# A change to a kernel

A Trainium2 kernel in raw Bass. Each change is traced through the code before it is run; then its result is given, and at the end why.

## The inputs

From the reference program:

~~~python
kernel_name = 'mk_seq_preln_d1_jaxref_r8_5d24b1'
~~~

The reference program's inputs, by name, type and shape:

~~~text
L0_attn_hidden_states: float32 [2, 1024, 128]
L0_attn_queries: float32 [128, 128]
L0_ffn_ln1_w: float32 [128]
L0_ffn_ln2_w: float32 [128]
L0_ffn_wqkv: float32 [192, 128]
L0_ffn_wo: float32 [128, 128]
L0_ffn_gate_w: float32 [8, 128]
L0_ffn_w13: float32 [8, 512, 128]
L0_ffn_w2: float32 [8, 128, 256]
~~~

## The kernel

This version passes the check below. Parts that the changes do not touch are left out, as marked.

~~~python
import concourse.bass as bass
from concourse import mybir
from contextlib import ExitStack
import itertools
P = 128
B, S, HID = 2, 1024, 128
NH, NKV, HD = 16, 4, 8
REP = NH // NKV
E, FFN = 8, 256
EPS = 1e-5
T = S // P
C2 = 512
NC_ = S // C2
TC = C2 // P
NG = B * NKV
# ... lines 16 to 18 left out
SLOTS = [(c, j) for c in range(NC_) for j in range(TC * (c + 1))]
NS = len(SLOTS)
PERIOD = """
# ... lines 22 to 25 left out
FIRST = """
    s0.2.0 s1.2.0 PLACE s2.0.0 s2.1.0 K0 s3.0.0 K1 s3.1.0 Q0 s4.0.0 t0 Q1 s4.2.1 Q2 s4.1.0 Q3 s5.0.0 V s5.2.1
    s5.1.0 p0.0 s6.0.0 p0.1 s6.0.1 p1.0 s6.1.0 p1.1 s6.1.1 v0 p2 s7.0.0 p3 s7.0.1 v1 s7.1.0 v2 s7.1.1 v3
# ... lines 29 to 68 stand in the diff
        return ("e", ("c", word[2:])) if word[0] == "c" else (word[0], word[2:])
    kind, nos = word[0], tuple(int(x) for x in word[1:].rstrip("-").split("."))
    if kind in "pv":
        return kind, nos[0], nos[1] if len(nos) > 1 else 0, 1 if word[-1] == "-" else 0
    return ("e", (kind,) + nos)
def issued(n, e):
# ... lines 75 to 78 left out
    first, end = {("t", 1): (1, NG + 1), ("o", 0): (1, NG + 1), ("o", 1): (2, NG + 2)}[e]
    return first <= n < end
# ... lines 81 to 87 stand in the diff
    words = [t for t in words if t[0] in "edx" or 0 <= n - t[3] < NG]
# ... lines 89 to 91 left out
def stream(n):
    words = [token(w) for w in EARLY] if n == 0 else work(n - 1) if n <= NG else [("e", ("o", 1))]
    return [t[1] for t in words if t[0] == "e" and issued(n, t[1])]
_ORDER = [(n, e) for n in range(NG + 2) for e in stream(n)]
_INDEX = {x: k for k, x in enumerate(_ORDER)}
STEP_AT = {x[1][1]: k for k, x in enumerate(_ORDER) if x[1][0] == "c"}
TAIL = min(k for k, x in enumerate(_ORDER) if x[0] == NG)
def idx(n, e):
    return _INDEX[n, e]
# ... lines 101 to 104 left out
NPB = 4 * REP
# ... lines 106 to 111 left out
RW, NROW = 64, 3 * HD
M_ROW = RW - 2
# ... lines 114 to 118 left out
DIAG = [j >= TC * c for c, j in SLOTS]
NARROW = [slot_cols(*x)[1] <= C2 // 2 for x in SLOTS]
HEADS = [((0, 2), (1, 3)) if narrow else ((0,), (1,), (2,), (3,)) for narrow in NARROW]
UNIT0 = [sum(len(HEADS[k]) for k in range(s)) for s in range(NS + 1)]
NU = UNIT0[NS]
MASK0 = [sum(DIAG[k] * (1 if NARROW[k] else 2) for k in range(s)) for s in range(NS + 1)]
NMASK = MASK0[NS]
def build_program(nc, x_in, queries, ln1, ln2, wqk, wo_t, gate_t, w13_t, w2_t,
                  cos_q, sin_q, cos_k, sin_k, out):
    F, FR, BF, I32 = mybir.dt.float32, mybir.dt.float32r, mybir.dt.bfloat16, mybir.dt.int32
    ALU, ACT, AX = mybir.AluOpType, mybir.ActivationFunctionType, mybir.AxisListType
    ctx = ExitStack()
    with ctx:
        def sb(name, shape, dt=F, scope=ctx):
            return scope.enter_context(nc.sbuf_tensor(name, shape, dt))
        def sem(name):
            return ctx.enter_context(nc.semaphore(name))
# ... lines 136 to 143 left out
        ot0, h2t0 = sb("ot0", [P, S]), sb("h2t0", [P, S])
        h2x = [[sb(f"h2x{b}{k}", [P, T, RWD]) for k in range(2)] for b in range(B)]
        s_tab = ExitStack()
        cq, sq = sb("cq", [P, S], F, s_tab), sb("sq", [P, S], F, s_tab)
        q_raw, rq_raw = sb("q_raw", [P, S], F, s_tab), sb("rq_raw", [P, S], F, s_tab)
        ck, sk = sb("ck", [64, C2], F, s_tab), sb("sk", [64, C2], F, s_tab)
# ... lines 150 to 156 stand in the diff
        wo_sb = sb("wo_sb", [P, HID])
        gate_sb = sb("gate_sb", [P, E])
# ... lines 159 to 164 stand in the diff
        start_i, start_of = sb("start_i", [P, NT], I32), sb("start_of", [P, NT])
# ... lines 166 to 171 left out
        m_half = sb("m_half", [P, T])
# ... lines 173 to 176 left out
        rms = sb("rms", [P, B * T])
# ... lines 178 to 185 left out
        lg, rest = sb("lg", [P, T, E]), sb("rest", [P, T, E])
# ... lines 187 to 189 left out
        lead, half_t = sb("lead", [P, T]), sb("half_t", [P, T])
        chosen = sb("chosen", [P, T + 1, E], BF)
        rounded, filled = sb("rounded", [P, E]), sb("filled", [P, E])
        filled_of, base = sb("filled_of", [P, E + 1, E]), sb("base", [P, E + 1])
# ... lines 194 to 197 left out
        expert = [sb(f"expert{b}", [1, 32], I32) for b in range(B)]
# ... lines 199 to 222 left out
        pt = sb("pt", [P, NPB, C2], F, s_b)
# ... lines 224 to 227 left out
        ot, h2t = [ot0, sb("ot1", [P, S], F, s_c)], [h2t0, sb("h2t1", [P, S], F, s_c)]
        sb("other_stacks", [P, 4 * S], F, s_c)
        xt = [sb(f"xt{i}", [P, P], F, s_c) for i in range(3)]
        silu = [sb(f"silu{i}", [P, 2 * P], F, s_c) for i in range(2)]
        gg = [sb(f"gg{i}", [P, 2 * P], F, s_c) for i in range(2)]
# ... lines 233 to 236 left out
        sp_ = [ctx.enter_context(nc.psum_tensor(f"sp{i}", [P, 2, C2], F)) for i in range(2)]
        tb = [ctx.enter_context(nc.psum_tensor(f"tb{i}", [P, C2], F)) for i in range(NTB)]
        o_bank = ctx.enter_context(nc.psum_tensor("o_bank", [P, C2], F))
        BK = [sp_[0][:, 0, :], sp_[0][:, 1, :], sp_[1][:, 0, :], sp_[1][:, 1, :],
              tb[0][:, :], tb[1][:, :], tb[2][:, :], o_bank[:, :]]
# ... lines 242 to 271 left out
        filled_in, ld_fill = sem("filled_in"), sem("ld_fill")
        y_n = sem("y_n")
        ld_qk = [sem(f"ld_qk{i}") for i in range(NQ)]
        s_ready, s_free = sem("s_ready"), sem("s_free")
# ... lines 276 to 279 left out
        ld_m = [[sem(f"ld_m{c}{i}") for i in range(2)] for c in range(NC_)]
        t_done = sem("t_done")
        e_done = sem("e_done")
        k_done = sem("k_done")
        pv_done = sem("pv_done")
        o_cp = sem("o_cp")
        c_tr, c_cp = sem("c_tr"), sem("c_cp")
# ... lines 287 to 293 stand in the diff
        c_ch, c_rk, c_pos, c_te, c_w = sem("c_ch"), sem("c_rk"), sem("c_pos"), sem("c_te"), sem("c_w")
        rank_of, cst2 = sem("rank_of"), sem("cst2")
        sent = [sem(f"sent{b}") for b in range(B)]
        ld_rows = [[sem(f"ld_rows{b}{q}") for q in range(len(LOADS))] for b in range(B)]
        p_xt, p_ab, p_gt, p_y = sem("p_xt"), sem("p_ab"), sem("p_gt"), sem("p_y")
        e_xt, e_s, e_g, e_gt, e_y = sem("e_xt"), sem("e_s"), sem("e_g"), sem("e_gt"), sem("e_y")
        back = [sem(f"back{b}") for b in range(B)]
        ld_z = [[sem(f"ld_z{b}{c}") for c in range(NC_)] for b in range(B)]
        d_x, d_add, d_acc = sem("d_x"), sem("d_add"), sem("d_acc")
# ... lines 303 to 305 left out
        x_v = x_in.rearrange("b (t p) d -> b p t d", p=P)
# ... lines 307 to 320 stand in the diff
                                k_scr[:, HD * n:HD * (n + 1), :]).then_inc(done, 16)
# ... lines 322 to 425 left out
        def _(pool):
# ... lines 427 to 463 left out
            for e in range(E):
                pool.memset(rev[:, e:e + 1], float(E - e)).then_inc(rank_of, 1)
            pool.memset(before_bf[:, :], 1.0).then_inc(cst2, 1)
# ... lines 467 to 474 stand in the diff
                               pattern=[[1, E + 1], [-1, E]], channel_multiplier=0).then_inc(cst2, 1)
            pool.tensor_copy(start_of[:, :], start_i[:, :]).then_inc(cst2, 1)
# ... lines 477 to 511 left out
            def aside(n):
                pool.wait_ge(a_tr2, 2 * B)
                for k in range(B * T * n // 4, B * T * (n + 1) // 4):
                    pool.tensor_scalar(y[:, k, :], x[:, k, :], mv[:, k, 0:1],
                                       rstd[:, k // T, 0, k % T:k % T + 1], ALU.subtract, ALU.mult).then_inc(y_n, 1)
            def send(b, i):
                k, t = i % 2, i // 2
                pool.indirect_dma_start(xs_d[b], bass.IndirectOffsetOnAxis(ap=pos[b][:, k, t:t + 1], axis=0),
# ... lines 520 to 530 stand in the diff
                        rotate(1)
# ... lines 532 to 534 left out
                            low_part(i)
# ... lines 536 to 550 stand in the diff
                    for t in range(REP // some):
                        if n + MASK0[s] + t:
                            pool.wait_ge(k_done, NMASK * n + MASK0[s] + t)
                        pool.wait_ge(e_done, NU * n + UNIT0[s] + 2 * t + 2)
                        p0 = (REP * s + some * t) % NPB
                        blk = pt[:, p0:p0 + some, 0:P]
# ... lines 557 to 599 stand in the diff
                bring_back(1, j)
        @block.scalar
        def _(act):
            def copy_t(b, c):
                act.wait_ge(a_tr, 2 * b + c + 1)
                act.copy(ht_a[b][:, C2 * c:C2 * (c + 1)], XA[b][1 + c]).then_inc(a_ht, 1)
# ... lines 606 to 706 left out
            def o_copy(n, c):
                act.wait_ge(pv_done, NS * n + (TC if c == 0 else NS))
# ... lines 709 to 764 stand in the diff
                v = NU * n + UNIT0[s] + k
                act.wait_ge(t_done, v + 1)
                if NS * n + s >= NPB // REP:
                    act.wait_ge(pv_done, NS * n + s - NPB // REP + 1)
                p0 = REP * s % NPB + heads[0]
                src = t_bank(v)[:, 0:w * len(heads)].rearrange("p (k n) -> p k n", k=len(heads))
                act.activation(pt[:, p0:p0 + 2 * len(heads) - 1:2, 0:w], src, ACT.Exp).then_inc(e_done, 1)
            def last_period(n):
                for word in LAST["act"]:
                    if word[0] == "x":
                        s, k = word[1:].split(".")
                        unit(n, int(s), int(k))
                    else:
                        kind, s, part, back = token(word)
                        o_copy(n - back, 0 if s == TC - 1 else 1)
# ... lines 780 to 805 left out
            def turned(i):
# ... lines 807 to 818 stand in the diff
                act.copy(y_out[b][:, j, :], YB[i % 2][:, 0:HID]).then_inc(e_y, 1)
            for b in range(B):
                for j in range(-2, NT + 2):
# ... lines 822 to 828 stand in the diff
                        second("act", STEPS, j)
        @block.vector
        def _(dve):
            steps = [0]
            def link(ins):
                steps[0] += 1
                ins.then_inc(vq, 1)
                dve.wait_ge(vq, steps[0])
# ... lines 837 to 876 left out
            def rotate(n, behind=None):
                X = XA[0]
# ... lines 879 to 920 left out
            def element(n, e):
                what, no = e, idx(n, e)
                src = sp_[slot_of(n, e)]
                dve.wait_ge(s_ready, no + 1)
                if what[0] == "s":
                    i, t, c = what[1:]
                    half, w = mx[:, 1, :, :, :] if i >= TC else mx[:, 0, :, :, :], keys_of(i, c)
                    if c != i // TC:
                        half = mx2[:, :, :, :]
                    if t == 2:
                        both = src[:, :, 0:2 * w].rearrange("p k (t n) -> p k t n", t=2)
                        dve.reduce_max(half[:, :, :, i % TC], both, AX.X).then_inc(s_free, 1)
                    else:
                        dve.reduce_max(half[:, :, t, i % TC], src[:, :, 0:w], AX.X).then_inc(s_free, 1)
                    if e in (scores(n, False)[-1], scores(n, True)[-1]):
                        dve.wait_ge(s_free, no + 1)
                        if i >= TC:
                            dve.tensor_tensor(mx[:, 1, :, :, :], mx[:, 1, :, :, :], mx2[:, :, :, :],
                                              ALU.max).then_inc(mx_in, 1)
                            dve.wait_ge(mx_in, n + 1)
                        negate(n, i // TC)
                elif what[0] == "c":
                    first_batch(what[1], no, src[:, 0, :])
                elif e == ("t", 0):
                    rows(n, 0, src)
                elif e == ("t", 1):
                    rows(n - 1, 1, src)
                elif e == ("o", 0):
                    o_norm(n - 1, 0, src[:, 0, :])
                else:
                    o_norm(n - 2, 1, src[:, 0, :])
            def rows(n, c, src):
                if n:
                    dve.wait_ge(ld_m[c][(n - 1) % 2], 32 * ((n - 1) // 2 + 1))
                dve.tensor_copy(m_rows[c][:, :], src[0:32, 0, 0:P]).then_inc(s_free, 1)
            def o_norm(n, c, bk):
                src = bk.rearrange("p (i h d) -> p i h d", i=TC, h=REP)
                dve.reciprocal(o_rec[c][:, :, :], src[:, :, :, HD]).then_inc(n_rc, 1)
                dve.wait_ge(n_rc, 2 * n + c + 1)
                dst = otok[:, TC * c:TC * (c + 1), n, :].rearrange("p i (h d) -> p i h d", h=REP)
# ... lines 961 to 966 stand in the diff
                    cs = slice(C2 * c, C2 * (c + 1))
                if step[0] == "a":
# ... lines 969 to 980 stand in the diff
                    dve.wait_ge(s_free, no + 1)
            c_steps = [0]
            def c_link(ins):
# ... lines 984 to 1004 stand in the diff
            def ranks(values, greatest):
                c_link(dve.tensor_tensor(key[:, :, :], values, of_token(greatest), ALU.is_equal))
                c_link(dve.tensor_tensor(key[:, :, :], key[:, :, :], rank, ALU.mult))
# ... lines 1008 to 1033 stand in the diff
                every = earlier[:, T, :]
                c_link(dve.tensor_scalar(rounded[:, :], every, (P - 1) / 2, float(P << 23), ALU.add, ALU.add))
                c_link(dve.tensor_scalar(filled[:, :], rounded[:, :], -float(P << 23), None, ALU.add))
                c_link(dve.tensor_tensor(filled_of[:, :, :], under[:, :, :],
                                         filled[:, :].unsqueeze(1).broadcast_to([P, E + 1, E]), ALU.mult))
# ... lines 1039 to 1088 stand in the diff
                    dve.wait_ge(p_y, i - 1)
                dve.tensor_copy(gt[i % 2][:, :], GT[:, 0:2 * P]).then_inc(e_gt, 1)
            def add_up(b, c):
                dve.wait_ge(ld_z[b][c], 32)
                dve.wait_ge(d_x, 2 * b + c + 1)
# ... lines 1094 to 1101 left out
                last.then_inc(d_acc, 1)
# ... lines 1103 to 1113 stand in the diff
                add_up(1, c)
        @block.tensor
        def _(pe):
# ... lines 1117 to 1295 left out
            def first_batch(step, bank):
                if step[0] in "awh":
                    c = int(step[1])
                if step[0] == "a":
                    pe.wait_ge(s_free, idx(NKV + c, ("o", c)) + 1)
# ... lines 1301 to 1303 left out
                elif step[0] == "w":
                    pe.wait_ge(s_free, STEP_AT[f"a{c}"] + 1)
                    for i in range(TC):
                        t = TC * c + i
# ... lines 1308 to 1351 stand in the diff
                earlier = bank[:, 0:(T + 1) * E].rearrange("p (t e) -> p t e", e=E)
                pe.matmul(earlier, before_bf[:, :], chosen[:, :, :], start=True, stop=False)
                for t in range(T):
# ... lines 1355 to 1370 stand in the diff
                    elif item[0] == "p":
# ... lines 1372 to 1377 stand in the diff
                        element(n + 1, item[1])
# ... lines 1379 to 1382 left out
            for word in FIRST:
# ... lines 1384 to 1396 left out
                else:
# ... lines 1398 to 1404 stand in the diff
                i = NT * b + j
# ... lines 1406 to 1417 stand in the diff
                pe.wait_ge(e_g, i + 1)
# ... lines 1419 to 1423 left out
            def down(i, e):
# ... lines 1425 to 1427 left out
                for f in range(2):
                    last = pe.matmul(YB[i % 2][:, 0:HID], gt[i % 2][:, P * f:P * (f + 1)], w2[:, e, f, :],
# ... lines 1430 to 1439 stand in the diff
                    if 0 <= j < NT:
# ... lines 1441 to 1457 left out
    scale = np.float32(HD ** -0.5)
    cq, sq = np.tile(cos * scale, (NH, 1)), np.tile(sin * scale, (NH, 1))
# ... lines 1460 to 1495 left out
~~~

## The check

Each version is built for the chip and then run in the instruction-level simulator with its race detector on. The run must end, and the outputs must be finite and agree with the reference within bounds. A version can fail by a data race, a semaphore race, a deadlock, NaN or inf, wrong values, a read of memory that it has not written, or a refusal by the build. The simulator fills memory that was never written with NaN and refuses most reads of bytes that still belong to an earlier tile.

## Change 1, to the kernel above

~~~diff
--- before.py
+++ after.py
@@ -29,40 +29,42 @@
 """.split()
 EARLY = [w for w in FIRST if w[0].islower()]
 EXTRA = {
-    4: {"s7.0.0": "c.a0", "s5.2.1": "c.a1"},
-    5: {"s1.2.0": "c.w0", "s6.1.0": "c.w1", "p2": "x.sq0", "p3": "x.sq1", "p4.0": "x.sq2", "p4.1": "x.sq3",
-        "p6.0": "x.n0", "p6.1": "x.n1", "p7.0": "x.n2", "p7.1": "x.n3", "s3.1.0": "c.h0", "s7.0.0": "c.h1"},
-    6: {"s2.0.0": "c.l", "s6.1.0": "d.first", "s6.1.1": "d.equal", "s7.1.1": "d.lead", "s2.1.0": "d.rest",
-        "s3.0.0": "d.second", "s5.1.0": "d.sums", "s6.0.1": "c.k", "s4.0.0": "d.rows", "s4.2.1": "d.experts",
-        "p6.0": "x.tanh", "s7.1.0": "d.gates"},
+    4: {"s1.2.0": "c.a0", "s7.1.1": "c.w0", "s4.0.0": "c.a1", "s5.0.0": "c.w1", "p7.0": "x.sq0", "p8.0": "x.sq1",
+        "p9.0": "x.sq2", "p9.1": "x.sq3"},
+    5: {"s1.2.0": "c.h0", "s2.1.0": "c.h1", "s0.2.0": "c.l", "s7.1.0": "d.first", "s7.0.1": "d.equal",
+        "s3.1.0": "d.lead", "s7.0.0": "d.rest", "s6.0.0": "d.second", "s5.2.1": "d.sums"},
+    6: {"s1.2.0": "c.k", "s6.1.0": "d.rows", "s6.1.1": "d.experts", "p5.0": "x.tanh", "s7.1.0": "d.gates"},
 }
-SENDS = 4
+O1_EARLY = 4, "s3.0.0"
+SENDS = 6
 LAST = {
     "pe": """
     p0.0 v10- v11- t1 p0.1 p1.0 p1.1 p2 p3 v0 p4.0 p4.1 v1 p5.0 p5.1 o1 v2 v3 p6.0
-    p6.1 v4 p7.0 v5 o0 p7.1 p8.0 p8.1 p9.0 v6 v7 p9.1 p10 v8 p11 v9 v10 v11
+    p6.1 v4 p7.0 v5 o0 p7.1 p8.0 attn0 p8.1 p9.0 v6 v7 wo0 p9.1 p10 v8 htr0 p11 R v9 v10 logits0 v11
     """.split(),
     "act": """
     x0.0 x0.1 v11- x0.2 x0.3 x1.0 x1.1 x1.2 x1.3 x2.0 x2.1 x3.0 x3.1 x4.0 x4.1 x4.2 x4.3 x5.0 x5.1 x5.2
     x5.3 v3 x6.0 x6.1 x6.2 x6.3 x7.0 x7.1 x7.2 x7.3 x8.0 x8.1 x8.2 x8.3 x9.0 x9.1 x9.2
     x9.3 x10.0 x10.1 x11.0 x11.1
     """.split(),
-    "dve": "t1 o1 o0".split(),
+    "dve": "t1 m0 m1 m2 m3 x0 o1 x1 o0 ot0 m8 sum0 m9 h2t0 m10 m11 raw0 square0".split(),
 }
+LAST_STEPS = "attn0 wo0 htr0 logits0 ot0 sum0 h2t0 raw0 square0 x0 x1".split()
 SECOND = {
-    "pe": {-1: "o1", 0: "attn0 attn1", 2: "wo0 wo1", 7: "htr0 htr1", 9: "logits", 13: "rank"},
-    "act": {0: "ot0 ot1", 3: "square0", 4: "square1", 7: "h2t0", 8: "h2t1", 10: "twin0", 11: "twin1", 13: "tanh"},
-    "dve": {-1: "o1", 2: "sum0", 3: "sum1", 5: "norm0", 6: "norm1", 9: "first", 10: "equal lead", 11: "rest second",
-            12: "sums", 13: "places", 15: "gates"},
+    "pe": {-2: "o1", 0: "attn1", 1: "wo1", 2: "htr1", 4: "logits1", 8: "rank"},
+    "act": {0: "ot1", 2: "square1", 3: "h2t1", 4: "twin0", 5: "twin1", 9: "tanh"},
+    "dve": {-2: "o1", 1: "sum1", 6: "scaled first equal", 7: "lead rest", 8: "second sums",
+            9: "places", 10: "experts", 11: "gates"},
 }
 NPAIR = 2 * S
 NT = (NPAIR + E * (P - 1)) // P
-RWD = HID + 1
-I_COL = HID
+RWD = HID + 2
+R_COL, I_COL = HID, HID + 1
 FILL = 4
 N_FILL = (NT + FILL - 1) // FILL
 LOADS = ((0, 2), (2, 5), (5, 11), (11, 17), (17, NT))
-OUTS_ROOT, OUTS_FIRST = 4, 11
+OUTS_ROOT, OUTS_FIRST = 1, 9
+RESIDUAL_AT = 6, 9
 ADD_AT = 16, 19
 def token(word):
     if word[1] == ".":
@@ -81,7 +83,11 @@
 def work(n):
     if n < 0:
         return [token(w) for w in EARLY]
-    words = [token(w) for word in PERIOD for w in [word] + EXTRA.get(n, {}).get(word, "").split()]
+    at, behind = O1_EARLY
+    order = PERIOD
+    if n == at:
+        order = [w for word in PERIOD if word != "o1" for w in ([word, "o1"] if word == behind else [word])]
+    words = [token(w) for word in order for w in [word] + EXTRA.get(n, {}).get(word, "").split()]
     if n == 0:
         early = [token(w) for w in EARLY]
         words = [t for t in words if t not in early or t[0] == "e"]
@@ -150,7 +156,7 @@
         k_raw, rk_raw = sb("k_raw", [64, C2], F, s_tab), sb("rk_raw", [64, C2], F, s_tab)
         s_tab.close()
         xs = [sb(f"xs{b}", [P, NT, RWD]) for b in range(B)]
-        sb("rest_of_tables", [P, 256])
+        sb("rest_of_tables", [P, 4 * S + 4 * C2 - B * NT * RWD])
         qmat = sb("qmat", [P, HID])
         ln1c, ln2c = sb("ln1c", [P, 1]), sb("ln2c", [P, 1])
         wqk_sb = sb("wqk_sb", [P, WQK])
@@ -159,6 +165,7 @@
         ident = sb("ident", [P, P])
         pick_bf = [sb(f"pick_bf{k}", [P, P], BF) for k in range(2)]
         mask_bf = sb("mask_bf", [P, P], BF)
+        greatest = sb("greatest", [P, P])
         sel = sb("sel", [P, 8, P], FR)
         before_bf, all_bf = sb("before_bf", [P, P], BF), sb("all_bf", [P, P], BF)
         under = sb("under", [P, E + 1, E])
@@ -287,7 +294,8 @@
         c_wo, c_h = sem("c_wo"), sem("c_h")
         c_ot, c_y, c_sq = sem("c_ot"), sem("c_y"), sem("c_sq")
         c_var, c_rms = sem("c_var"), sem("c_rms")
-        c_lg = sem("c_lg")
+        c_lg, c_raw = sem("c_lg"), sem("c_raw")
+        c_prod = sem("c_prod")
         c_sh, c_ex = sem("c_sh"), sem("c_ex")
         c_tw = sem("c_tw")
         cv = sem("cv")
@@ -307,14 +315,14 @@
         K_DONE, Q_DONE, QK_DONE = 16 * 3 * NC_, 16 * 3 * NC_, 16 * (REP + 2)
         o_acc = o_bank
         XA = [(BK[0], BK[1], BK[2], BK[3]), (BK[4], BK[5], BK[6], BK[7])]
-        BANKS_C = BK[3], BK[2]
+        BANKS_C = (BK[0], BK[1]), (BK[3], BK[2])
         AB, XT, GT, YB = (BK[0], BK[1]), BK[6], BK[4], (BK[5], BK[7])
         T_LAST = [tb[(NU * (NG - 1) + k) % NTB][:, :] for k in range(NTB)] + [BK[3]]
         def t_bank(v):
             return tb[v % NTB][:, :] if v < NU * (NG - 1) else T_LAST[(v - NU * (NG - 1)) % NTB_LAST]
         def second(engine, steps, at):
             for word in SECOND[engine].get(at, "").split():
-                steps[word](1, BANKS_C)
+                steps[word](1)
         def load_keys(queue, n, done):
             for half in range(2):
                 queue.dma_start(k_stk[n % NQ][RW * half:RW * half + NROW, :].bitcast(F),
@@ -467,8 +475,11 @@
             pool.memset(all_bf[:, :], 1.0).then_inc(cst2, 1)
             pool.memset(under[:, :, :], 1.0).then_inc(cst2, 1)
             pool.memset(chosen[:, :, :], 0.0).then_inc(cst2, 1)
+            pool.memset(greatest[:, :], 3.0e38).then_inc(cst2, 1)
             pool.iota(start_i[:, :], [[P, NT]], base=0, channel_multiplier=0).then_inc(cst2, 1)
-            pool.wait_ge(cst2, 5)
+            pool.wait_ge(cst2, 6)
+            pool.affine_select(out=greatest[:, :], in_=greatest[:, :], compare_op=ALU.is_ge, fill=0.0, base=0,
+                               pattern=[[1, P]], channel_multiplier=-1).then_inc(cst2, 1)
             pool.affine_select(out=before_bf[:, :], in_=before_bf[:, :], compare_op=ALU.is_ge, fill=0.0, base=-1,
                                pattern=[[1, P]], channel_multiplier=-1).then_inc(cst2, 1)
             pool.affine_select(out=under[:, :, :], in_=under[:, :, :], compare_op=ALU.is_ge, fill=0.0, base=-1,
@@ -520,11 +531,14 @@
                                         h2x[b][k][:, t, :], None, bounds_check=NT * P - 1,
                                         oob_is_err=False).then_inc(sent[b], 16)
             def twin():
-                pool.wait_ge(c_h, 2)
+                pool.wait_ge(s_free, STEP_AT["w1"] + 1)
                 pool.tensor_copy(h2x[0][1][:, :, 0:HID], h2x[0][0][:, :, 0:HID]).then_inc(c_tw, 2)
-                pool.wait_ge(c_tw, 2)
+            def may_send(b):
+                pool.wait_ge(ld_fill, 16 * B * N_FILL)
+                pool.wait_ge(c_pos, b + 1)
+                pool.wait_ge(c_rms, 2 * (b + 1))
+                pool.wait_ge(c_tw, 2 * (b + 1))
             def period(n):
-                sends = iter(range(2 * T) if n == NG - 2 else range(SENDS + NMASK // 2, 2 * T) if n == NG - 1 else ())
                 for s, (c, j) in enumerate(SLOTS):
                     if s == TC and n == 0:
                         load_first(2)
@@ -536,15 +550,14 @@
                     elif s == TC and n < 6:
                         if n == 2:
                             fill()
-                        aside(n - 2)
                         if n == 5:
                             c_root(0)
+                            twin()
+                        aside(n - 2)
                     elif s == TC and n == 6:
-                        twin()
-                        pool.wait_ge(ld_fill, 16 * B * N_FILL)
-                        pool.wait_ge(c_pos, 1)
-                        for _ in range(SENDS):
-                            send(0, next(sends))
+                        may_send(0)
+                        for i in range(SENDS):
+                            send(0, i)
                     if not DIAG[s]:
                         continue
                     some = REP if NARROW[s] else 2
@@ -557,43 +570,31 @@
                         pool.tensor_tensor(tick[:, 1:2], tick[:, 0:1], tick[:, 0:1], ALU.mult)
                         pool.affine_select(out=blk, in_=blk, compare_op=ALU.is_ge, fill=0.0, base=0,
                                            pattern=[[0, some], [1, P]], channel_multiplier=-1).then_inc(k_done, 1)
-                        if n == NG - 1 or (n == NG - 2 and s >= TC):
-                            for i in itertools.islice(sends, 1):
-                                send(0, i)
             def c_root(b):
                 r = rms[:, T * b:T * (b + 1)]
-                pool.wait_ge(c_sq, T * (b + 1))
+                pool.wait_ge(c_sq, (T, T + 1 + TC)[b])
                 pool.tensor_scalar(r, r, EPS, None, ALU.add).then_inc(c_var, 1)
                 pool.wait_ge(c_var, b + 1)
-                pool.tensor_tensor(r, r, m_half[:, :], ALU.pow).then_inc(c_rms, 1)
-            for n in range(NG):
+                pool.tensor_tensor(h2x[b][0][:, :, R_COL], r, m_half[:, :], ALU.pow).then_inc(c_rms, 1)
+                pool.wait_ge(c_rms, 2 * b + 1)
+                pool.tensor_copy(h2x[b][1][:, :, R_COL], h2x[b][0][:, :, R_COL]).then_inc(c_rms, 1)
+            for n in range(NG - 1):
                 period(n)
+            for i in range(SENDS, 2 * T):
+                send(0, i)
             def bring_back(b, j):
                 pool.wait_ge(e_y, NT * b + j + 1)
                 pool.indirect_dma_start(z_d[b], bass.IndirectOffsetOnAxis(
                                             ap=xs[b][:, j, I_COL:I_COL + 1].bitcast(I32), axis=0),
                                         y_out[b][:, j, :], None, bounds_check=NPAIR + NT * P - 1,
                                         oob_is_err=False).then_inc(back[b], 16)
-            def add_residual(b):
-                if b == 0:
-                    pool.wait_ge(s_free, STEP_AT["w1"] + 1)
-                else:
-                    pool.wait_ge(c_y, 2)
-                for c in range(NC_):
-                    xs_ = x[:, T * b + TC * c:T * b + TC * (c + 1), :].rearrange("p t d -> p (t d)")
-                    ys = y[:, T * b + TC * c:T * b + TC * (c + 1), :].rearrange("p t d -> p (t d)")
-                    pool.tensor_tensor(xs_, xs_, ys, ALU.add).then_inc(d_x, 1)
-            add_residual(0)
             for j in range(OUTS_FIRST):
                 bring_back(0, j)
                 if j + 1 == OUTS_ROOT:
                     c_root(1)
-            pool.wait_ge(c_pos, 2)
-            pool.wait_ge(c_h, 4)
-            pool.wait_ge(c_tw, 4)
+            may_send(1)
             for i in range(2 * T):
                 send(1, i)
-            add_residual(1)
             for j in range(OUTS_FIRST, NT):
                 bring_back(0, j)
             for j in range(NT):
@@ -709,56 +710,37 @@
                 if n:
                     act.wait_ge(s_ready, idx(n, ("o", 0)) + 1 if c == 0 else idx(n + 1, ("o", 1)) + 1)
                 act.copy(o_sb[c][:, :], o_acc[:, :]).then_inc(o_cp, 1)
-            def c_ot_copy(c):
-                def step(b, X):
-                    act.wait_ge(c_tr, c + 1)
-                    act.copy(ot[b][:, C2 * c:C2 * (c + 1)], X[c]).then_inc(c_ot, 1)
-                return step
             def square(b, tiles):
                 for i in tiles:
                     k = T * b + i
-                    act.activation(h2x[b][1][:, i, 0:HID], y[:, k, :], ACT.Square, scale=HID ** -0.5,
+                    act.activation(y[:, k, :], h2x[b][0][:, i, 0:HID], ACT.Square, scale=HID ** -0.5,
                                    accum_out=rms[:, k:k + 1]).then_inc(c_sq, 1)
-            def c_square(c):
-                def step(b, X):
-                    act.wait_ge(c_y, c + 1)
-                    square(1, range(TC * c, TC * (c + 1)))
-                return step
-            def c_twin(c):
-                def step(b, X):
-                    act.wait_ge(c_rms, 2)
-                    for i in range(TC * c, TC * (c + 1)):
-                        k = T + i
-                        last = act.activation(h2x[1][1][:, i, 0:HID], y[:, k, :], ACT.Copy, scale=rms[:, k:k + 1])
-                    last.then_inc(c_tw, 1)
-                return step
             def first_square(q):
                 def step():
-                    act.wait_ge(filled_in, 2 * B)
                     act.wait_ge(s_free, STEP_AT[f"w{q // 2}"] + 1)
                     square(0, (2 * q, 2 * q + 1))
                 return step
-            def first_norm(q):
-                def step():
-                    act.wait_ge(c_rms, 1)
-                    for i in (2 * q, 2 * q + 1):
-                        last = act.activation(h2x[0][0][:, i, 0:HID], y[:, i, :], ACT.Copy, scale=rms[:, i:i + 1])
-                    if q % 2:
-                        last.then_inc(c_h, 1)
+            def c_ot_copy(b):
+                act.wait_ge(c_tr, 3)
+                act.copy(ot[b][:, C2:S], BANKS_C[1][0]).then_inc(c_ot, 1)
+            def c_square(b):
+                act.wait_ge(c_y, 2)
+                square(b, range(TC, T))
+            def c_twin(c):
+                def step(b):
+                    act.wait_ge(c_y, c + 1)
+                    act.copy(h2x[b][1][:, TC * c:TC * (c + 1), 0:HID],
+                             h2x[b][0][:, TC * c:TC * (c + 1), 0:HID]).then_inc(c_tw, 1)
                 return step
-            def c_h2t(c):
-                def step(b, X):
-                    act.wait_ge(c_tr, 2 + c + 1)
-                    act.activation(h2t[1][:, C2 * c:C2 * (c + 1)], X[c], ACT.Copy,
-                                   scale=ln2c[:, 0:1]).then_inc(c_cp, 1)
-                return step
-            def c_tanh(b, X):
+            def c_h2t(b):
+                act.wait_ge(c_tr, 4)
+                act.activation(h2t[b][:, C2:S], BANKS_C[1][0], ACT.Copy, scale=ln2c[:, 0:1]).then_inc(c_cp, 1)
+            def c_tanh(b):
                 act.wait_ge(c_sh, b + 1)
                 act.activation(half_t[:, :], lead[:, :], ACT.Tanh, scale=0.5).then_inc(c_ex, 1)
-            STEPS = {"ot0": c_ot_copy(0), "ot1": c_ot_copy(1), "square0": c_square(0), "square1": c_square(1),
-                     "twin0": c_twin(0), "twin1": c_twin(1), "h2t0": c_h2t(0), "h2t1": c_h2t(1), "tanh": c_tanh}
-            FIRST_STEPS = {"tanh": lambda: c_tanh(0, None), **{f"sq{q}": first_square(q) for q in range(4)},
-                           **{f"n{q}": first_norm(q) for q in range(4)}}
+            STEPS = {"ot1": c_ot_copy, "square1": c_square, "twin0": c_twin(0), "twin1": c_twin(1),
+                     "h2t1": c_h2t, "tanh": c_tanh}
+            FIRST_STEPS = {"tanh": lambda: c_tanh(0), **{f"sq{q}": first_square(q) for q in range(4)}}
             def unit(n, s, k):
                 w = slot_cols(*SLOTS[s])[1]
                 heads = HEADS[s][k]
@@ -807,12 +789,14 @@
                 act.wait_ge(p_xt, i + 1)
                 if i >= 3:
                     act.wait_ge(p_ab, i - 2)
-                act.activation(xt[i % 3][:, :], XT[:, 0:P], ACT.Copy, scale=ln2c[:, 0:1]).then_inc(e_xt, 1)
-            def gate(i):
+                act.activation(xt[i % 3][:, :], XT[:, P * (i % 2):P * (i % 2 + 1)], ACT.Copy, scale=ln2c[:, 0:1]).then_inc(e_xt, 1)
+            def gate(b, j):
+                i = NT * b + j
                 act.wait_ge(p_ab, i + 1)
                 if i >= 2:
                     act.wait_ge(e_g, i - 1)
-                act.activation(silu[i % 2][:, :], AB[i % 2][:, 0:2 * P], ACT.Silu).then_inc(e_s, 1)
+                act.activation(silu[i % 2][:, :], AB[i % 2][:, 0:2 * P], ACT.Silu,
+                               scale=xs[b][:, j, R_COL:R_COL + 1]).then_inc(e_s, 1)
             def take_out(b, j):
                 i = NT * b + j
                 act.wait_ge(p_y, i + 1)
@@ -822,7 +806,7 @@
                     if j + 2 < NT:
                         turned(NT * b + j + 2)
                     if 0 <= j < NT:
-                        gate(NT * b + j)
+                        gate(b, j)
                     if j >= 2:
                         take_out(b, j - 2)
                     if b == 0:
@@ -961,6 +945,10 @@
                 dve.tensor_tensor(dst, src[:, :, :, 0:HD],
                                   o_rec[c][:, :, :].unsqueeze(3).broadcast_to([P, TC, REP, HD]),
                                   ALU.mult).then_inc(s_free, 1)
+            def residual(b, c, src):
+                ts = slice(TC * c, TC * (c + 1))
+                return dve.tensor_tensor(h2x[b][0][:, ts, 0:HID], y[:, T * b + TC * c:T * b + TC * (c + 1), :],
+                                         src.rearrange("p (t d) -> p t d", t=TC), ALU.add)
             def first_batch(step, no, src):
                 if step[0] in "awh":
                     c = int(step[1])
@@ -969,12 +957,13 @@
                     dve.tensor_copy(ot[0][:, cs], src).then_inc(s_free, 1)
                 elif step[0] == "w":
                     dve.wait_ge(y_n, TC * (c + 1))
-                    ys = y[:, TC * c:TC * (c + 1), :].rearrange("p t d -> p (t d)")
-                    dve.tensor_tensor(ys, ys, src, ALU.add).then_inc(s_free, 1)
+                    residual(0, c, src).then_inc(s_free, 1)
                 elif step[0] == "h":
                     dve.tensor_scalar(h2t[0][:, cs], src, ln2c[:, 0:1], None, ALU.mult).then_inc(s_free, 1)
                 elif step == "l":
-                    dve.tensor_copy(lg[:, :, :], src[:, 0:T * E].rearrange("p (t e) -> p t e", t=T)).then_inc(s_free, 1)
+                    dve.wait_ge(c_rms, 1)
+                    dve.tensor_tensor(lg[:, :, :], src[:, 0:T * E].rearrange("p (t e) -> p t e", t=T),
+                                      of_token(h2x[0][0][:, :, R_COL]), ALU.mult).then_inc(s_free, 1)
                     dve.wait_ge(s_free, no + 1)
                 else:
                     places(src).then_inc(s_free, 1)
@@ -984,21 +973,39 @@
                 c_steps[0] += 1
                 ins.then_inc(cv, 1)
                 dve.wait_ge(cv, c_steps[0])
+            def c_ot_copy(b):
+                dve.wait_ge(c_tr, 1)
+                dve.tensor_copy(ot[b][:, 0:C2], BANKS_C[0][0]).then_inc(c_ot, 1)
             def c_sum(c):
-                def step(b, X):
+                def step(b):
                     dve.wait_ge(c_wo, c + 1)
                     dve.wait_ge(y_n, T * b + TC * (c + 1))
-                    ys = y[:, T * b + TC * c:T * b + TC * (c + 1), :].rearrange("p t d -> p (t d)")
-                    dve.tensor_tensor(ys, ys, X[c], ALU.add).then_inc(c_y, 1)
+                    residual(b, c, BANKS_C[c][1]).then_inc(c_y, 1)
                 return step
-            def c_norm(c):
-                def step(b, X):
-                    dve.wait_ge(c_rms, b + 1)
-                    for i in range(TC * c, TC * (c + 1)):
-                        k = T * b + i
-                        last = dve.tensor_scalar(h2x[b][0][:, i, 0:HID], y[:, k, :], rms[:, k:k + 1], None, ALU.mult)
-                    last.then_inc(c_h, 1)
-                return step
+            def c_square(b):
+                dve.wait_ge(c_y, 1)
+                rows_ = h2x[b][0][:, 0:TC, 0:HID]
+                dve.scalar_tensor_tensor(y[:, T * b:T * b + TC, :], rows_, 1.0 / HID, rows_,
+                                         ALU.mult, ALU.mult).then_inc(c_prod, 1)
+                dve.wait_ge(c_prod, 1)
+                dve.reduce_sum(rms[:, T * b:T * b + TC], y[:, T * b:T * b + TC, :], AX.X).then_inc(c_sq, 1)
+            def c_h2t(b):
+                dve.wait_ge(c_tr, 2)
+                dve.tensor_scalar(h2t[b][:, 0:C2], BANKS_C[0][0], ln2c[:, 0:1], None, ALU.mult).then_inc(c_cp, 1)
+            def c_raw_logits(b):
+                dve.wait_ge(c_lg, 1)
+                dve.tensor_copy(lg[:, 0:TC, :], BANKS_C[0][1][:, 0:TC * E].rearrange("p (t e) -> p t e", t=TC)
+                                ).then_inc(c_raw, 1)
+            def c_scaled(b):
+                dve.wait_ge(c_raw, 1)
+                dve.wait_ge(c_lg, 2)
+                dve.wait_ge(c_rms, 2 * b + 1)
+                of = [h2x[b][0][:, TC * c:TC * (c + 1), R_COL].unsqueeze(2).broadcast_to([P, TC, E])
+                      for c in range(NC_)]
+                dve.tensor_tensor(lg[:, 0:TC, :], lg[:, 0:TC, :], of[0], ALU.mult)
+                c_link(dve.tensor_tensor(lg[:, TC:T, :],
+                                         BANKS_C[1][1][:, 0:TC * E].rearrange("p (t e) -> p t e", t=TC),
+                                         of[1], ALU.mult))
             def of_token(a):
                 return a.unsqueeze(2).broadcast_to([P, T, E])
             rank = rev[:, :].unsqueeze(1).broadcast_to([P, T, E])
@@ -1008,26 +1015,23 @@
             def one_of_rank(to):
                 c_link(dve.reduce_max(r_key[:, :], key[:, :, :], AX.X))
                 c_link(dve.tensor_tensor(to, key[:, :, :], of_token(r_key[:, :]), ALU.is_equal))
-            def c_first(b, X):
+            def c_first(b):
                 dve.wait_ge(rank_of, E)
-                if b:
-                    dve.wait_ge(c_lg, 1)
-                    c_link(dve.tensor_copy(lg[:, :, :], X[0][:, 0:T * E].rearrange("p (t e) -> p t e", t=T)))
                 c_link(dve.reduce_max(r8[:, 0, :], lg[:, :, :], AX.X))
-            def c_equal(b, X):
+            def c_equal(b):
                 ranks(lg[:, :, :], r8[:, 0, :])
                 one_of_rank(first_of[:, :, :])
-            def c_lead(b, X):
+            def c_lead(b):
                 c_link(dve.scalar_tensor_tensor(rest[:, :, :], first_of[:, :, :], MASKED, lg[:, :, :],
                                                 ALU.mult, ALU.add))
                 c_link(dve.reduce_max(r8[:, 1, :], rest[:, :, :], AX.X))
                 dve.tensor_tensor(lead[:, :], r8[:, 0, :], r8[:, 1, :], ALU.subtract).then_inc(c_sh, 1)
-            def c_rest(b, X):
+            def c_rest(b):
                 ranks(rest[:, :, :], r8[:, 1, :])
-            def c_second(b, X):
+            def c_second(b):
                 one_of_rank(second_of[:, :, :])
-            def c_sums(b, X):
-                dve.wait_ge(cst2, 8)
+            def c_sums(b):
+                dve.wait_ge(cst2, 10)
                 dve.tensor_tensor(chosen[:, 0:T, :], first_of[:, :, :], second_of[:, :, :], ALU.add).then_inc(c_ch, 1)
             def places(src):
                 earlier = src[:, 0:(T + 1) * E].rearrange("p (t e) -> p t e", e=E)
@@ -1039,50 +1043,70 @@
                 c_link(dve.reduce_sum(base[:, :], filled_of[:, :, :], AX.X))
                 return dve.tensor_tensor(row_of[:, :, :], earlier[:, 0:T, :],
                                          base[:, 0:E].unsqueeze(1).broadcast_to([P, T, E]), ALU.add)
-            def c_rows(b, X):
+            def c_rows(b):
                 dve.tensor_tensor(row_k[:, 0, :, :], row_of[:, :, :], first_of[:, :, :], ALU.mult)
                 c_link(dve.tensor_tensor(row_k[:, 1, :, :], row_of[:, :, :], second_of[:, :, :], ALU.mult))
                 c_link(dve.reduce_sum(pos_f[:, :, :], row_k[:, :, :, :], AX.X))
                 dve.tensor_copy(pos[b][:, :, :], pos_f[:, :, :]).then_inc(c_pos, 1)
-            def c_experts(b, X):
+            def c_experts(b):
                 c_link(dve.tensor_tensor(ended[:, :, :], start_of[0:1, :].unsqueeze(2).broadcast_to([1, NT, E]),
                                          base[0:1, 1:E + 1].unsqueeze(1).broadcast_to([1, NT, E]), ALU.is_ge))
                 c_link(dve.reduce_sum(n_ended[:, :], ended[:, :, :], AX.X))
                 dve.tensor_scalar(expert[b][:, 0:NT], n_ended[:, :], float(E - 1), None, ALU.min).then_inc(c_te, 1)
-            def c_places(b, X):
+            def c_places(b):
                 dve.wait_ge(c_rk, 1)
-                c_link(places(X[1]))
-                c_rows(b, X)
-                c_experts(b, X)
-            def c_gates(b, X):
+                c_link(places(BANKS_C[1][0]))
+                c_rows(b)
+            def c_gates(b):
                 dve.wait_ge(c_ex, b + 1)
                 for k, half in enumerate((0.5, -0.5)):
                     last = dve.tensor_scalar(gate_w[:, b, k, :], half_t[:, :], half, 0.5, ALU.mult, ALU.add)
                 last.then_inc(c_w, 1)
-            STEPS = {"o1": lambda b, X: element(NG + 1, ("o", 1)), "sum0": c_sum(0), "sum1": c_sum(1),
-                     "norm0": c_norm(0), "norm1": c_norm(1), "rows": c_rows, "experts": c_experts,
+            def add_residual(b, c):
+                dve.wait_ge(s_free, STEP_AT["w1"] + 1) if b == 0 else dve.wait_ge(c_y, 2)
+                xs_ = x[:, T * b + TC * c:T * b + TC * (c + 1), :]
+                dve.tensor_tensor(xs_, xs_, h2x[b][0][:, TC * c:TC * (c + 1), 0:HID], ALU.add).then_inc(d_x, 1)
+            STEPS = {"o1": lambda b: element(NG + 1, ("o", 1)), "ot0": c_ot_copy, "sum0": c_sum(0), "sum1": c_sum(1),
+                     "square0": c_square, "h2t0": c_h2t, "raw0": c_raw_logits, "scaled": c_scaled,
+                     "x0": lambda b: add_residual(0, 0), "x1": lambda b: add_residual(0, 1),
+                     "rows": c_rows, "experts": c_experts,
                      "first": c_first, "equal": c_equal, "lead": c_lead, "rest": c_rest, "second": c_second,
                      "sums": c_sums, "places": c_places, "gates": c_gates}
+            def masks(n, s):
+                some = REP if NARROW[s] else 2
+                for t in range(REP // some):
+                    dve.wait_ge(k_done, NMASK * n + MASK0[s] + t)
+                    dve.wait_ge(e_done, NU * n + UNIT0[s] + 2 * t + 2)
+                    p0 = (REP * s + some * t) % NPB
+                    blk = pt[:, p0:p0 + some, 0:P]
+                    dve.tensor_tensor(blk, blk, greatest[:, :].unsqueeze(1).broadcast_to([P, some, P]),
+                                      ALU.min).then_inc(k_done, 1)
             def period(n):
                 for item in work(n):
                     if item[0] == "e":
                         element(n + 1, item[1])
                     elif item[0] == "d":
-                        STEPS[item[1]](0, None)
+                        STEPS[item[1]](0)
             def last_period(n):
                 for word in LAST["dve"]:
-                    element(n + 1, token(word)[1])
+                    if word in LAST_STEPS:
+                        STEPS[word](1)
+                    elif word[0] == "m":
+                        masks(n, int(word[1:]))
+                    else:
+                        element(n + 1, token(word)[1])
             dve.wait_ge(cst, N_CST)
             period(-1)
             for n in range(NG - 1):
                 period(n)
             last_period(NG - 1)
-            def product(i):
+            def product(b, j):
+                i = NT * b + j
                 dve.wait_ge(e_s, i + 1)
                 if i >= 2:
                     dve.wait_ge(p_gt, i - 1)
-                dve.tensor_tensor(gg[i % 2][:, :], silu[i % 2][:, :], AB[i % 2][:, 2 * P:4 * P],
-                                  ALU.mult).then_inc(e_g, 1)
+                dve.scalar_tensor_tensor(gg[i % 2][:, :], AB[i % 2][:, 2 * P:4 * P], xs[b][:, j, R_COL:R_COL + 1],
+                                         silu[i % 2][:, :], ALU.mult, ALU.mult).then_inc(e_g, 1)
             def turned(i):
                 dve.wait_ge(p_gt, i + 1)
                 if i >= 2:
@@ -1103,11 +1127,13 @@
             for b in range(B):
                 for j in range(-2, NT + 1):
                     if 0 <= j < NT:
-                        product(NT * b + j)
+                        product(b, j)
                     if j > 0:
                         turned(NT * b + j - 1)
                     if b == 0:
                         second("dve", STEPS, j)
+                    elif j in RESIDUAL_AT:
+                        add_residual(1, RESIDUAL_AT.index(j))
                     elif j in ADD_AT:
                         add_up(0, ADD_AT.index(j))
             for c in range(NC_):
@@ -1308,44 +1334,44 @@
                         last = pe.matmul(bank[:, P * i:P * (i + 1)], ot[0][:, P * t:P * (t + 1)], wo_sb[:, :],
                                          start=True, stop=True)
                 elif step[0] == "h":
-                    pe.wait_ge(c_h, c + 1)
+                    pe.wait_ge(s_free, STEP_AT[f"w{c}"] + 1)
                     for i in range(TC):
                         last = pe.transpose(bank[:, P * i:P * (i + 1)], h2x[0][0][:, TC * c + i, 0:HID], ident[:, :])
                 elif step == "l":
                     pe.wait_ge(s_free, STEP_AT["h1"] + 1)
-                    last = logits(0, bank)
+                    last = logits(0, bank, range(T))
                 else:
                     pe.wait_ge(c_ch, 1)
                     last = ranks(bank)
                 return last
             def c_attn(c):
-                def step(b, X):
-                    if c == 0:
-                        pe.wait_ge(s_free, len(_ORDER))
+                def step(b):
+                    pe.wait_ge(s_free, idx(NG + c, ("o", c)) + 1)
                     for i in range(TC):
                         src = otok[:, TC * c + i, NKV * b:NKV * (b + 1), :].rearrange("p g d -> p (g d)")
-                        last = pe.transpose(X[c][:, P * i:P * (i + 1)], src, ident[:, :])
+                        last = pe.transpose(BANKS_C[c][0][:, P * i:P * (i + 1)], src, ident[:, :])
                     last.then_inc(c_tr, 1)
                 return step
             def c_wo_mm(c):
-                def step(b, X):
+                def step(b):
                     pe.wait_ge(c_ot, c + 1)
                     for i in range(TC):
                         t = TC * c + i
-                        last = pe.matmul(X[c][:, P * i:P * (i + 1)], ot[b][:, P * t:P * (t + 1)],
+                        last = pe.matmul(BANKS_C[c][1][:, P * i:P * (i + 1)], ot[b][:, P * t:P * (t + 1)],
                                          wo_sb[:, :], start=True, stop=True)
                     last.then_inc(c_wo, 1)
                 return step
             def c_h2_tr(c):
-                def step(b, X):
-                    pe.wait_ge(c_h, 2 * b + c + 1)
+                def step(b):
+                    pe.wait_ge(c_y, c + 1)
                     for i in range(TC):
-                        last = pe.transpose(X[c][:, P * i:P * (i + 1)], h2x[b][0][:, TC * c + i, 0:HID], ident[:, :])
+                        last = pe.transpose(BANKS_C[c][0][:, P * i:P * (i + 1)], h2x[b][0][:, TC * c + i, 0:HID],
+                                            ident[:, :])
                     last.then_inc(c_tr, 1)
                 return step
-            def logits(b, bank):
-                for i in range(T):
-                    last = pe.matmul(bank[:, E * i:E * (i + 1)], h2t[b][:, P * i:P * (i + 1)], gate_sb[:, :],
+            def logits(b, bank, tiles):
+                for k, i in enumerate(tiles):
+                    last = pe.matmul(bank[:, E * k:E * (k + 1)], h2t[b][:, P * i:P * (i + 1)], gate_sb[:, :],
                                      start=True, stop=True)
                 return last
             def ranks(bank):
@@ -1355,16 +1381,31 @@
                     last = pe.matmul(earlier[:, t + 1:T + 1, :], all_bf[:, :],
                                      chosen[:, t:t + 1, :].broadcast_to([P, T - t, E]), start=False, stop=t == T - 1)
                 return last
-            def c_logits(b, X):
-                pe.wait_ge(c_cp, 2)
-                logits(1, X[0]).then_inc(c_lg, 1)
-            def c_rank(b, X):
+            def c_logits(c):
+                def step(b):
+                    pe.wait_ge(c_cp, c + 1)
+                    logits(b, BANKS_C[c][1], range(TC * c, TC * (c + 1))).then_inc(c_lg, 1)
+                return step
+            def c_rank(b):
                 pe.wait_ge(c_ch, 2)
-                ranks(X[1]).then_inc(c_rk, 1)
-            STEPS = {"o1": lambda b, X: element(NG + 1, ("o", 1)), "attn0": c_attn(0), "attn1": c_attn(1), "wo0": c_wo_mm(0), "wo1": c_wo_mm(1),
-                     "htr0": c_h2_tr(0), "htr1": c_h2_tr(1), "logits": c_logits, "rank": c_rank}
+                ranks(BANKS_C[1][0]).then_inc(c_rk, 1)
+            STEPS = {"o1": lambda b: element(NG + 1, ("o", 1)), "attn0": c_attn(0), "attn1": c_attn(1),
+                     "wo0": c_wo_mm(0), "wo1": c_wo_mm(1), "htr0": c_h2_tr(0), "htr1": c_h2_tr(1),
+                     "logits0": c_logits(0), "logits1": c_logits(1), "rank": c_rank}
+            def experts_of(b):
+                pe.wait_ge(c_te, b + 1)
+                loads, of = nc.values_load_multi_w_load_instructions(
+                    expert[b][0:1, 0:NT], engines=(mybir.EngineType.PE,), min_val=0, max_val=E - 1,
+                    skip_runtime_bounds_check_because="a count of none to E, with E - 1 as its maximum")
+                return of
             def last_period(n):
                 for word in LAST["pe"]:
+                    if word == "R":
+                        of = experts_of(0)
+                        continue
+                    if word in LAST_STEPS:
+                        STEPS[word](1)
+                        continue
                     item = token(word)
                     if item[0] == "e":
                         element(n + 1, item[1])
@@ -1372,6 +1413,7 @@
                         units(n, item[1], item[2])
                     else:
                         times_v(n - item[3], item[1])
+                return of
             def period(n):
                 for item in work(n):
                     if item[0] == "e":
@@ -1398,7 +1440,7 @@
                     element(0, token(word)[1])
             for n in range(NG - 1):
                 period(n)
-            last_period(NG - 1)
+            of = last_period(NG - 1)
             pe.wait_ge(ld_moe, 32)
             pe.wait_ge(e_done, NU * NG)
             def turn_rows(b, j):
@@ -1406,12 +1448,14 @@
                 for q, (j0, j1) in enumerate(LOADS):
                     if j == j0:
                         pe.wait_ge(ld_rows[b][q], 16)
-                if i:
-                    pe.wait_ge(e_xt, i)
-                pe.transpose(XT[:, 0:P], xs[b][:, j, 0:HID], ident[:, :]).then_inc(p_xt, 1)
+                if i >= 2:
+                    pe.wait_ge(e_xt, i - 1)
+                pe.transpose(XT[:, P * (i % 2):P * (i % 2 + 1)], xs[b][:, j, 0:HID], ident[:, :]).then_inc(p_xt, 1)
             def up(i, e):
                 pe.wait_ge(e_xt, i + 1)
-                if i >= 2:
+                if i < 2:
+                    pe.wait_ge(c_raw, 1)
+                else:
                     pe.wait_ge(e_g, i - 1)
                 pe.matmul(AB[i % 2], xt[i % 3][:, :], w13[:, e, :], start=True, stop=True).then_inc(p_ab, 1)
             def turn_products(i):
@@ -1430,10 +1474,8 @@
                                      start=f == 0, stop=f == 1)
                 last.then_inc(p_y, 1)
             for b in range(B):
-                pe.wait_ge(c_te, b + 1)
-                loads, of = nc.values_load_multi_w_load_instructions(
-                    expert[b][0:1, 0:NT], engines=(mybir.EngineType.PE,), min_val=0, max_val=E - 1,
-                    skip_runtime_bounds_check_because="a count of none to E, with E - 1 as its maximum")
+                if b:
+                    of = experts_of(b)
                 for j in range(-2, NT + 2):
                     if j + 2 < NT:
                         turn_rows(b, j + 2)
~~~

### Trace

1. Hunks in order.
   - EXTRA, O1_EARLY, SENDS, LAST and SECOND move the step schedule. RWD becomes 130, with R_COL 128 and I_COL 129.
   - `work` moves o1 in period 4.
   - The pad tensor is resized and `greatest` is added, as are semaphores c_raw and c_prod. BANKS_C becomes two pairs, (BK0,BK1) and (BK3,BK2).
   - Pool: cst2 counts, twin, may_send, c_root writing R_COL, masks only for n < NG-1, add_residual gone.
   - Act: squares write y from h2x. Steps ot1, square1, twin, h2t1. XT is read in halves. Silu gets a scale from xs.
   - DVE: residual into h2x, ot0, square0, h2t0, raw0, scaled, masks of the last period, product scaled by R_COL.
   - PE: per-chunk steps, R, XT halves with a wait one tile looser, and a c_raw wait in `up`.

2. Space. The tables take 4*1024 + 4*512 = 6144 floats. NT = (2048+1016)//128 = 23, so both xs take 2*23*130 = 5980 and the pad is 164: exactly the table area. Before it was 5934+256 = 6190, so this shrinks by 184 bytes. `greatest` adds 512 and the four h2x add 128. Growth is 456 bytes; the total cannot be formed.

3. cst2. There are six increments before the wait of 6 (before_bf, all_bf, under, chosen, greatest, start_i), then three selects and one copy, giving 10. `dve.wait_ge(cst2, 10)` in c_sums matches, and runs on DVE in period 5, before `masks` reads `greatest` in period 7. The upper triangle holds 3e38 and the rest 0. Min with a non-negative exp gives the same mask as the select.

4. Do the DVE masks cover the last group? DIAG slots are 0-3 and 8-11, and LAST has m0-m3 and m8-m11. Slots 0, 1, 8 and 9 take two masks each, the narrow ones one: NMASK 12. k_done continues from Pool's 84 with the same formula, and m0 waits for 84. Wide slots wait for 2 then 4 units; narrow ones wait for their 2. The count closes.

5. Can the last period deadlock?
   - PE v0 needs m0. Act x4 needs v0 and x5 needs v1. Act's v3 copy needs PE v3, which needs m3.
   - PE o0 follows, then DVE o0. attn0 waits for that s_free, and DVE ot0 waits for c_tr 1.
   - m8 needs p8.1, which is issued after attn0. wo0 needs c_ot 1, and v6 and v7 carry no mask.
   - sum0 needs wo0. m9 needs p9.1, htr0 needs c_y 1 and v8 needs m8. h2t0 needs c_tr 2, m10 needs p10 and m11 needs p11.
   - logits0 follows v9 and v10, which need m9 and m10. raw0 follows m11, so v11 is free.
   
   No cycle is visible.

6. The new counters for b = 1. c_tr is attn0 1, htr0 2, attn1 3, htr1 4; the waits are 1 and 2 on DVE, 3 and 4 on Act. c_ot and c_cp each get DVE's first, and Act's second only after PE has issued attn1 or htr1. c_sq is 8 + 1 + 4 = 13, and `(T, T + 1 + TC)[1]` is 13. c_rms ends at 2 and 4, with 2*b+1 between. c_tw gets 2 from Pool and 1+1 from Act. All agree.

7. Who writes h2x before it is read? `residual` writes columns 0:HID and c_root writes R_COL into copy 0, then copy 1 after its wait. may_send waits for c_rms 2(b+1) and c_tw. Act no longer waits on filled_in. DVE's first write of h2x[0] comes after y_n 4, incremented by Pool in period 2 after `fill()`. The writer under filled_in is left out, so this is not guessed at. So is the filler's value of R_COL for padding rows.

8. y reuse. Act square(0) overwrites y after the w step's s_free. DVE square0 overwrites y tiles 8-11 after its own sum0, and c_prod separates product and sum. add_residual reads h2x rather than y, so overwriting y is harmless. x tiles of batch 0 were read by `aside` before y_n 8.

9. Arithmetic. The logits are scaled by r after the gate matmul. Silu takes scale r and the product multiplies the other half by r. Both are linear in the unnormalised row, so values agree. The new scalar_tensor_tensor has one PSUM tensor (AB) and one SBUF tensor (silu), which is legal.

10. Banks of the tail. attn0 writes BK0, wo0 BK1, htr0 BK0 after c_y, logits0 BK1 after c_cp 1. up(0) and up(1) wait for c_raw 1, after both reads. Which slot the final o1 uses rests on `slot_of`, left out. attn1 writes BK3 only after e_done NU*NG and the last s_free.

11. XT is BK[6], one 2 KiB bank: 512 floats, of which half 0 is columns 0:128 and half 1 is 128:256. Before, PE waited `e_xt, i` ahead of each transpose, so Act's read of tile i-1 was over. Now it is `if i >= 2: pe.wait_ge(e_xt, i - 1)`. By hand: i=0 writes columns 0:128 and increments p_xt to 1. Act may then start reading XT[:, 0:128]. i=1 has no e_xt wait and writes columns 128:256. For i=2 the wait is e_xt 1, so the read of tile 1 can be running. For i=12 it is e_xt 11, which leaves tile 11's read open.

12. Does another PE wait close it? `up(i)` waits for e_xt i+1, but its place in the loop is left out. turn_rows(j+2) is issued at the top of the body, and xt has three buffers with Act waiting for p_ab i-2, which suits an `up` that lags. If up(j+1) follows turn_rows(j+2), it only covers tile j+1; the next transpose meets the read of tile j+2. LOADS gates start only at tiles 0, 2, 5, 11 and 17, so they do not separate tiles 0 and 1. The bytes are disjoint, but the PSUM page of the Trainium skill says a TensorE write and a ScalarE read in one bank and quadrant collide even at disjoint columns, and asks for guarding by bank. Both use all 128 partitions. No printed line closes this.

13. Weighing. Mask handover, counters, last-period order and scaling close. The unordered pair on BK6 between PE's transpose of tile i+1 and Act's read of tile i is the one fault the printed lines show. It depends on bank-level checking and on the unseen place of `up`. Behind it stand the filler's R_COL and the slot of the last o1. The forecast is a PSUM bank conflict at the start of the expert loop, with a pass nearly as likely.

Verdict before the run: it fails with a data race (chance of passing: 46 in 100).

### Result

The version failed with a data race.

~~~text
PsumBankConflict: PSUM bank conflict (core 0): PE WRITE(tb2) and the earlier Activation READ(tb2) both use PSUM bank 6, partitions 0-31, and nothing orders them: the earlier instruction is Activation instruction #404 and engine PE is only synchronized with Activation instructions through #403.
Prior Instruction I-2140 : ACT Activation wait:S[p_xt]>=1 out=[dt.float32@xt0_set:[[128, 128], [1, 128]]] in=[dt.float32@tb2_set:[[512, 128], [1, 128]], 0, dt.float32@ln2c_set:[[1, 128], [1, 1]], 0] func=ActivationFunctionType.Copy  update:S[e_xt]++1
Current Instruction I-6488 :  PE Matmult out=[dt.float32@tb2_set+128:[[512, 128], [1, 128]]] in=[dt.float32@ident_set:[[128, 128], [1, 128]], dt.float32@xs0_set+130:[[2990, 128], [1, 128]]] start_tensor_calc=True stop_tensor_calc=True is_transpose=True tile_size=(128, 128) tile_position=(0, 0)  update:S[p_xt]++1
~~~

## Trying a fix

Steps 11 and 12 found this: XT is tb2, bank 6. I-2140 is Act's read of tile 0 in columns 0:128, I-6488 PE's transpose of tile 1 at offset 128. The repair must order every e_xt read before the next transpose, since no printed tail bank is spare.

~~~diff
--- before.py
+++ after.py
@@ -1449,6 +1449,6 @@
                     if j == j0:
                         pe.wait_ge(ld_rows[b][q], 16)
-                if i >= 2:
-                    pe.wait_ge(e_xt, i - 1)
+                if i:
+                    pe.wait_ge(e_xt, i)
                 pe.transpose(XT[:, P * (i % 2):P * (i % 2 + 1)], xs[b][:, j, 0:HID], ident[:, :]).then_inc(p_xt, 1)
             def up(i, e):
~~~

The wait for e_xt i puts the read of tile i-1 before the transpose of tile i, whichever half it writes. The kernel before the change used the same count, so a new deadlock is unlikely; no count or space total moves. The remaining risk is a fault hidden behind this one: the filler's value in R_COL, the bank of the last o1 beside up(0), or a later step. A pass is likelier than not. Chance of passing: 76 in 100.

The patched version passed the check.

The run confirms that `pe.wait_ge(e_xt, i)` orders the pair; it was not on a chip. This cures the fault but gives up the overlap of copy and next transpose, leaving the two column ranges without use. "no printed tail bank is spare" holds only early: `scaled` at 6 and `places` at 9 are the last printed reads of BK[2] and BK[3]. From then on, a second bank for `XT` could replace the wait between neighbouring tiles, provided its first write is ordered after those reads. The reported pair, tiles 0 and 1, comes before both.

## Why change 1 failed

The PSUM page of the Trainium skill decides the case: order is needed per bank and quadrant, not per address. Before the change, `if i: pe.wait_ge(e_xt, i)` put each transpose after the previous copy.

On a chip the two accesses can do harm whenever they overlap in time: the page measures a TensorE write against a ScalarE read, disjoint columns included, as `PSUM_COLLISION`, and says that colliding readers mostly get wrong data.

The trace in hindsight. Steps 11 and 12 decided it and hold: the first has the bank and the missing wait at i = 1, the second the rule that disjoint columns do not help.

Step 12 left open where `up` is issued; at i = 1 the message shows that nothing supplied the order. Step 7 rested on the unseen `filled_in` writer and the filler's `R_COL`, and step 10 on `slot_of`. The patched version keeps those lines and passed, so the simulator found no fault in them; that says nothing about a chip.

To carry over. When a change splits a PSUM buffer into column ranges and loosens the wait between a TensorE write and another engine's read, check whether the ranges share a bank and quadrant; if they do, the write still needs the previous read's completion.
